# Start-up work moved between the vector and pool engines, and the order of the bias and norm steps at the head of the vector engine's y phase

A Trainium2 kernel in raw Bass, reviewed for correctness before it was run.

## The reference

~~~python
import numpy as np
import jax
import jax.numpy as jnp
def _softmax(x, axis=-1):
    return jax.nn.softmax(x, axis=axis)
def _gelu(x):
    return jax.nn.gelu(x, approximate=True)
def _silu(x):
    return jax.nn.silu(x)
def _sigmoid(x):
    return jax.nn.sigmoid(x)
def _layernorm(x, axis=-1, eps=1e-05):
    m = jnp.mean(x, axis=axis, keepdims=True)
    v = jnp.var(x, axis=axis, keepdims=True)
    return (x - m) / jnp.sqrt(v + eps)
def _scatter_add(tgt, idx, src, axis=0):
    return tgt.at[idx].add(src)
def _segment_sum(src, seg, n):
    return jax.ops.segment_sum(src, seg, n)
kernel_name = 'mk_seq_preln_d2_jaxref_r8_e3ba84'
def setup_inputs(seed: int=0):
    np.random.seed(seed)
    _w = jnp.asarray
    def _L0_attn_setup():
        import jax, jax.numpy as jnp
        import numpy as np
        FEATS = 128
        HEAD = 16
        HEAD_DIM = FEATS // HEAD
        EPS = 1e-12
        def _l2norm(t):
            n = jnp.sqrt(jnp.sum(t * t, axis=-1, keepdims=True))
            return t / jnp.maximum(n, EPS)
        key = jax.random.key(seed)
        ks = jax.random.split(key, 10)
        s = 0.02
        inp = {'x': jax.random.normal(ks[0], (4, 256, FEATS), dtype=jnp.float32), 'Wq': jax.random.normal(ks[1], (FEATS, FEATS), dtype=jnp.float32) * s, 'bq': jnp.zeros((FEATS,), dtype=jnp.float32), 'Wk': jax.random.normal(ks[2], (FEATS, FEATS), dtype=jnp.float32) * s, 'bk': jnp.zeros((FEATS,), dtype=jnp.float32), 'Wv': jax.random.normal(ks[3], (FEATS, FEATS), dtype=jnp.float32) * s, 'bv': jnp.zeros((FEATS,), dtype=jnp.float32), 'Wo': jax.random.normal(ks[4], (FEATS, FEATS), dtype=jnp.float32) * s, 'bo': jnp.zeros((FEATS,), dtype=jnp.float32), 'm': jnp.full((HEAD,), 0.5, dtype=jnp.float32)}
        return inp
    _L0_attn_in = _L0_attn_setup()
    def _L0_ffn_setup():
        import jax, jax.numpy as jnp
        import numpy as np
        DIM = 128
        INTER = 128
        N_EXPERTS = 8
        TOPK = 2
        N_SHARED = 2
        key = jax.random.key(seed)
        ks = jax.random.split(key, 10)
        s = 0.02
        return {'x': jax.random.normal(ks[0], (4, 256, DIM), dtype=jnp.float32), 'gate_w': jax.random.normal(ks[1], (N_EXPERTS, DIM), dtype=jnp.float32) * s, 'gate_bias': jax.random.normal(ks[2], (N_EXPERTS,), dtype=jnp.float32) * s, 'w1': jax.random.normal(ks[3], (N_EXPERTS, INTER, DIM), dtype=jnp.float32) * s, 'w3': jax.random.normal(ks[4], (N_EXPERTS, INTER, DIM), dtype=jnp.float32) * s, 'w2': jax.random.normal(ks[5], (N_EXPERTS, DIM, INTER), dtype=jnp.float32) * s, 'sw1': jax.random.normal(ks[6], (N_SHARED * INTER, DIM), dtype=jnp.float32) * s, 'sw3': jax.random.normal(ks[7], (N_SHARED * INTER, DIM), dtype=jnp.float32) * s, 'sw2': jax.random.normal(ks[8], (DIM, N_SHARED * INTER), dtype=jnp.float32) * s}
    _L0_ffn_in = _L0_ffn_setup()
    def _L1_attn_setup():
        import jax, jax.numpy as jnp
        import numpy as np
        EMBED_DIM = 128
        NUM_HEADS = 16
        HEAD_DIM = EMBED_DIM // NUM_HEADS
        WINDOW_SIZE = 32
        SCALE = 1.0 / np.sqrt(HEAD_DIM)
        def _band_mask(T):
            i = jnp.arange(T)[:, None]
            j = jnp.arange(T)[None, :]
            full = j > i
            band = full & (j >= i - (WINDOW_SIZE - 1))
            return band
        key = jax.random.key(seed)
        kx, kq, kk, kv, ko = jax.random.split(key, 5)
        B, T, C = (2, 256, EMBED_DIM)
        x = jax.random.normal(kx, (B, T, C), dtype=jnp.float32)
        s = 1.0 / np.sqrt(C)
        Wq = jax.random.uniform(kq, (C, C), dtype=jnp.float32, minval=-s, maxval=s)
        Wk = jax.random.uniform(kk, (C, C), dtype=jnp.float32, minval=-s, maxval=s)
        Wv = jax.random.uniform(kv, (C, C), dtype=jnp.float32, minval=-s, maxval=s)
        Wo = jax.random.uniform(ko, (C, C), dtype=jnp.float32, minval=-s, maxval=s)
        return {'x': x, 'Wq': Wq, 'Wk': Wk, 'Wv': Wv, 'Wo': Wo}
    _L1_attn_in = _L1_attn_setup()
    def _L1_ffn_setup():
        import jax, jax.numpy as jnp
        import numpy as np
        import math
        B, L, D = (4, 512, 128)
        F = 512
        E = 16
        CAP_FACTOR = 1.0
        EPS = 1e-05
        key = jax.random.key(seed)
        ks = jax.random.split(key, 8)
        std = 0.02
        return {'x': jax.random.normal(ks[0], (B, L, D), dtype=jnp.float32), 'norm_weight': jnp.ones((D,), dtype=jnp.float32), 'router_weight': jax.random.normal(ks[1], (E, D), dtype=jnp.float32) * std, 'router_bias': jnp.zeros((E,), dtype=jnp.float32), 'fc1_weight': jax.random.normal(ks[2], (E, F, D), dtype=jnp.float32) * std, 'fc1_bias': jnp.zeros((E, F), dtype=jnp.float32), 'fc2_weight': jax.random.normal(ks[3], (E, D, F), dtype=jnp.float32) * std, 'fc2_bias': jnp.zeros((E, D), dtype=jnp.float32)}
    _L1_ffn_in = _L1_ffn_setup()
    _d = {'L0_attn_x': _L0_attn_in['x'], 'L0_attn_Wq': _L0_attn_in['Wq'], 'L0_attn_bq': _L0_attn_in['bq'], 'L0_attn_Wk': _L0_attn_in['Wk'], 'L0_attn_bk': _L0_attn_in['bk'], 'L0_attn_Wv': _L0_attn_in['Wv'], 'L0_attn_bv': _L0_attn_in['bv'], 'L0_attn_Wo': _L0_attn_in['Wo'], 'L0_attn_bo': _L0_attn_in['bo'], 'L0_attn_m': _L0_attn_in['m'], 'L0_ffn_gate_w': _L0_ffn_in['gate_w'], 'L0_ffn_gate_bias': _L0_ffn_in['gate_bias'], 'L0_ffn_w1': _L0_ffn_in['w1'], 'L0_ffn_w3': _L0_ffn_in['w3'], 'L0_ffn_w2': _L0_ffn_in['w2'], 'L0_ffn_sw1': _L0_ffn_in['sw1'], 'L0_ffn_sw3': _L0_ffn_in['sw3'], 'L0_ffn_sw2': _L0_ffn_in['sw2'], 'L1_attn_Wq': _L1_attn_in['Wq'], 'L1_attn_Wk': _L1_attn_in['Wk'], 'L1_attn_Wv': _L1_attn_in['Wv'], 'L1_attn_Wo': _L1_attn_in['Wo'], 'L1_ffn_norm_weight': _L1_ffn_in['norm_weight'], 'L1_ffn_router_weight': _L1_ffn_in['router_weight'], 'L1_ffn_router_bias': _L1_ffn_in['router_bias'], 'L1_ffn_fc1_weight': _L1_ffn_in['fc1_weight'], 'L1_ffn_fc1_bias': _L1_ffn_in['fc1_bias'], 'L1_ffn_fc2_weight': _L1_ffn_in['fc2_weight'], 'L1_ffn_fc2_bias': _L1_ffn_in['fc2_bias']}
    _x0 = _d['L0_attn_x']
    _d['L0_attn_x'] = jax.random.normal(jax.random.fold_in(jax.random.key(seed), 1), (16, 512, 128), dtype=_x0.dtype)
    del _x0
    return _d
def reference(L0_attn_x, L0_attn_Wq, L0_attn_bq, L0_attn_Wk, L0_attn_bk, L0_attn_Wv, L0_attn_bv, L0_attn_Wo, L0_attn_bo, L0_attn_m, L0_ffn_gate_w, L0_ffn_gate_bias, L0_ffn_w1, L0_ffn_w3, L0_ffn_w2, L0_ffn_sw1, L0_ffn_sw3, L0_ffn_sw2, L1_attn_Wq, L1_attn_Wk, L1_attn_Wv, L1_attn_Wo, L1_ffn_norm_weight, L1_ffn_router_weight, L1_ffn_router_bias, L1_ffn_fc1_weight, L1_ffn_fc1_bias, L1_ffn_fc2_weight, L1_ffn_fc2_bias):
    def _L0_attn_ref(x, Wq, bq, Wk, bk, Wv, bv, Wo, bo, m):
        import jax, jax.numpy as jnp
        import numpy as np
        FEATS = 128
        HEAD = 16
        HEAD_DIM = FEATS // HEAD
        EPS = 1e-12
        def _l2norm(t):
            n = jnp.sqrt(jnp.sum(t * t, axis=-1, keepdims=True))
            return t / jnp.maximum(n, EPS)
        b, n, f = x.shape
        def proj(W, bias):
            y = x @ W + bias
            return y.reshape(b, n, HEAD, HEAD_DIM).transpose(0, 2, 1, 3)
        q = _l2norm(proj(Wq, bq))
        k = _l2norm(proj(Wk, bk))
        v = proj(Wv, bv)
        sim = jnp.einsum('bhid,bhjd->bhij', q, k)
        sigma_m = jax.nn.sigmoid(m).reshape(1, HEAD, 1, 1)
        scaling = jnp.asarray(n, dtype=x.dtype) ** sigma_m
        attn = sim / scaling
        out = jnp.einsum('bhij,bhjd->bhid', attn, v)
        out = out.transpose(0, 2, 1, 3).reshape(b, n, f)
        return out @ Wo + bo
    def _L0_ffn_ref(x, gate_w, gate_bias, w1, w3, w2, sw1, sw3, sw2):
        import jax, jax.numpy as jnp
        import numpy as np
        DIM = 128
        INTER = 128
        N_EXPERTS = 8
        TOPK = 2
        N_SHARED = 2
        shape = x.shape
        xt = x.reshape(-1, shape[-1])
        scores = jax.nn.softmax((xt @ gate_w.T).astype(jnp.float32), axis=-1)
        _, idx = jax.lax.top_k(scores + gate_bias, TOPK)
        weights = jnp.take_along_axis(scores, idx, axis=1).astype(x.dtype)
        y = jnp.zeros_like(xt)
        for e in range(N_EXPERTS):
            gate_e = jnp.sum(jnp.where(idx == e, weights, 0.0), axis=1)
            h = jax.nn.silu(xt @ w1[e].T) * (xt @ w3[e].T)
            y = y + gate_e[:, None] * (h @ w2[e].T)
        z = jax.nn.silu(xt @ sw1.T) * (xt @ sw3.T) @ sw2.T
        return (y + z).reshape(shape)
    def _L1_attn_ref(x, Wq, Wk, Wv, Wo):
        import jax, jax.numpy as jnp
        import numpy as np
        EMBED_DIM = 128
        NUM_HEADS = 16
        HEAD_DIM = EMBED_DIM // NUM_HEADS
        WINDOW_SIZE = 32
        SCALE = 1.0 / np.sqrt(HEAD_DIM)
        def _band_mask(T):
            i = jnp.arange(T)[:, None]
            j = jnp.arange(T)[None, :]
            full = j > i
            band = full & (j >= i - (WINDOW_SIZE - 1))
            return band
        B, T, C = x.shape
        H, D = (NUM_HEADS, HEAD_DIM)
        q = jnp.einsum('btc,oc->bto', x, Wq).reshape(B, T, H, D)
        k = jnp.einsum('btc,oc->bto', x, Wk).reshape(B, T, H, D)
        v = jnp.einsum('btc,oc->bto', x, Wv).reshape(B, T, H, D)
        att = jnp.einsum('bqhd,bkhd->bhqk', q, k) * SCALE
        mask = _band_mask(T)
        att = jnp.where(mask[None, None, :, :], -jnp.inf, att)
        att = jax.nn.softmax(att, axis=-1)
        out = jnp.einsum('bhqk,bkhd->bqhd', att, v).reshape(B, T, C)
        return jnp.einsum('btc,oc->bto', out, Wo)
    def _L1_ffn_ref(x, norm_weight, router_weight, router_bias, fc1_weight, fc1_bias, fc2_weight, fc2_bias):
        import jax, jax.numpy as jnp
        import numpy as np
        import math
        B, L, D = (4, 512, 128)
        F = 512
        E = 16
        CAP_FACTOR = 1.0
        EPS = 1e-05
        b, l, d = x.shape
        n_tokens = b * l
        n_experts = router_weight.shape[0]
        capacity = max(1, math.ceil(CAP_FACTOR * n_tokens / n_experts))
        top_k = min(capacity, n_tokens)
        xf = x.reshape(n_tokens, d)
        rms = jnp.sqrt(jnp.mean(xf * xf, axis=-1, keepdims=True) + EPS)
        xn = xf / rms * norm_weight
        logits = xn @ router_weight.T + router_bias
        probs = jax.nn.softmax(logits, axis=-1)
        _, idx = jax.lax.top_k(logits.T, top_k)
        xe = xn[idx]
        h = jnp.einsum('ecd,efd->ecf', xe, fc1_weight) + fc1_bias[:, None, :]
        h = jax.nn.gelu(h, approximate=False)
        y = jnp.einsum('ecf,edf->ecd', h, fc2_weight) + fc2_bias[:, None, :]
        gates = jnp.take_along_axis(probs.T, idx, axis=1)
        flat_idx = idx.reshape(-1)
        contrib = (y * gates[:, :, None]).reshape(-1, d)
        output = jnp.zeros((n_tokens, d), dtype=x.dtype).at[flat_idx].add(contrib)
        gate_sums = jnp.zeros((n_tokens, 1), dtype=x.dtype).at[flat_idx].add(gates.reshape(-1, 1))
        assigned = gate_sums > 0
        output = jnp.where(assigned, output / jnp.where(assigned, gate_sums, 1.0), output)
        return output.reshape(b, l, d)
    x = L0_attn_x
    x = x + _L0_attn_ref(_layernorm(x, axis=-1), L0_attn_Wq, L0_attn_bq, L0_attn_Wk, L0_attn_bk, L0_attn_Wv, L0_attn_bv, L0_attn_Wo, L0_attn_bo, L0_attn_m)
    x = x + _L0_ffn_ref(_layernorm(x, axis=-1), L0_ffn_gate_w, L0_ffn_gate_bias, L0_ffn_w1, L0_ffn_w3, L0_ffn_w2, L0_ffn_sw1, L0_ffn_sw3, L0_ffn_sw2)
    x = x + _L1_attn_ref(_layernorm(x, axis=-1), L1_attn_Wq, L1_attn_Wk, L1_attn_Wv, L1_attn_Wo)
    x = x + _L1_ffn_ref(_layernorm(x, axis=-1), L1_ffn_norm_weight, L1_ffn_router_weight, L1_ffn_router_bias, L1_ffn_fc1_weight, L1_ffn_fc1_bias, L1_ffn_fc2_weight, L1_ffn_fc2_bias)
    return x
_drawn_inputs = setup_inputs
def setup_inputs(seed=0):
    import zlib
    import numpy as np
    out = dict(_drawn_inputs(seed))
    spreads = {'L0_attn_bq': (0.0, 0.414),
     'L0_attn_bk': (0.0, 0.1),
     'L0_attn_bv': (0.0, 0.1),
     'L0_attn_bo': (0.0, 0.1),
     'L0_attn_m': (0.5, 0.6),
     'L1_ffn_norm_weight': (1.0, 0.6),
     'L1_ffn_router_bias': (0.0, 2.0),
     'L1_ffn_fc1_bias': (0.0, 0.465),
     'L1_ffn_fc2_bias': (0.0, 0.304)}
    factors = {'L0_ffn_gate_w': 8.0,
     'L0_ffn_gate_bias': 8.0,
     'L0_ffn_w1': 8.0,
     'L0_ffn_w3': 8.0,
     'L0_ffn_w2': 8.0,
     'L0_ffn_sw1': 4.682,
     'L0_ffn_sw3': 4.79,
     'L0_ffn_sw2': 4.686,
     'L1_attn_Wq': 3.133,
     'L1_attn_Wk': 3.044,
     'L1_ffn_fc1_weight': 3.35}
    for name, (base, spread) in spreads.items():
        noise = np.random.default_rng([zlib.crc32(name.encode()), seed]).standard_normal(out[name].shape)
        drawn = base * np.exp(spread * noise) if base else spread * noise
        out[name] = jnp.asarray(drawn.astype(out[name].dtype))
    for name, factor in factors.items():
        out[name] = (out[name] * factor).astype(out[name].dtype)
    return out
~~~

## The kernel before

This version passed the check below.

Parts that the change does not touch are left out, as marked.

~~~python
import numpy as np
import concourse.bass as bass
import concourse.mybir as mybir
from contextlib import ExitStack
F32, BF16, F16, I32, I16, U16 = (mybir.dt.float32, mybir.dt.bfloat16, mybir.dt.float16, mybir.dt.int32, mybir.dt.int16,
                                 mybir.dt.uint16)
ALU = mybir.AluOpType
ACT = mybir.ActivationFunctionType
X = mybir.AxisListType.X
P = 128
BATCH, SEQ, D = 16, 512, 128
Q = SEQ // P
TOK = BATCH * SEQ
TILES = TOK // P
HEADS, HD = 16, 8
E0, TOPK, SHARED = 8, 2, 2
U0 = E0 + SHARED
E1, FF = 16, 512
CAP = TOK // E1
FC = FF // P
CC = CAP // P
EPS = 1e-5
L2_EPS_SQ = 1e-24
SCALE = float(1.0 / np.sqrt(HD))
MASKED = -1.0e38
PARTS = 3
QK_ROWS = PARTS * PARTS * HD
MX_ROW = QK_ROWS
K_ROWS = QK_ROWS + PARTS
FILLS = HEADS // 2 * 5
ADDED = U0 - 1
ROW = D + E1
GJ = TILES // 8
def build_kernel(nc, a, out):
    ctx = ExitStack()
    with ctx:
        def sb(name, shape, dt=F32):
            return ctx.enter_context(nc.sbuf_tensor(name, shape, dt))
        early = ExitStack()
        def sb1(name, shape, dt=F32):
            return early.enter_context(nc.sbuf_tensor(name, shape, dt))
        def sem(name):
            return ctx.enter_context(nc.semaphore(name))
        qk_parts = nc.dram_tensor("qk_parts", (BATCH, 2, 2 * PARTS - 1, P, SEQ), BF16, kind="Internal").ap()
        xn_rows = nc.dram_tensor("xn_rows", (TOK, ROW), F32, kind="Internal").ap()
        out_rows = out.rearrange("b s d -> (b s) d")
        fa = [ctx.enter_context(nc.psum_tensor(f"fa{i}", [P, 512], F32)) for i in range(3)]
        facc = ctx.enter_context(nc.psum_tensor("facc", [P, 512], F32))
        ba = [ctx.enter_context(nc.psum_tensor(f"ba{i}", [P, 512], F32)) for i in range(3)]
        bo = ctx.enter_context(nc.psum_tensor("bo", [P, 512], F32))
# ... lines 51 to 130 left out
        QT = sb1("QT", [P, HEADS, SEQ], BF16)
        KT = sb1("KT", [P, HEADS, SEQ], BF16)
# ... lines 133 to 150 left out
        W = TOK // 8
# ... lines 152 to 160 left out
        def sb2(name, shape, dt=F32):
            return choice.enter_context(nc.sbuf_tensor(name, shape, dt))
        keys = sb2("keys", [P, W], I32)
        search = ExitStack()
        def sb3(name, shape, dt=F32):
            return search.enter_context(nc.sbuf_tensor(name, shape, dt))
# ... lines 167 to 181 left out
        LT = sb3("LT", [P, W])
# ... lines 183 to 209 left out
        contrib = [sb(f"contrib{i}", [P, CC, D]) for i in range(2)]
        names = """s_wfront s_wexperts s_wback s_cst s_one s_scal s_x s_lnf s_xres s_varf s_rsf s_T1 s_nT1 s_kvq s_kvqe s_sq
            s_kqn s_kvt s_kvm s_qT s_qnT s_kvo s_kvoc s_at0 s_x1 s_x1n s_T2 s_nT2 s_lgm s_lge s_exf s_lgx s_gates
            s_h1 s_h3 s_sil s_hh s_ym s_gd s_x1g s_x2 s_fc
            s_pad s_wqk s_lnb s_varb s_rsb s_T3 s_nT3 s_q s_k s_v s_p1 s_r1 s_p2 s_p3 s_vp s_qkw s_qk0 s_qk1 s_S s_red s_nmp s_nmt
            s_nmT s_mx0 s_mx1 s_st s_exp s_pv s_oT s_tr s_norm s_aTt s_aT s_wo s_x3 s_row s_T4 s_nT4 s_l1 s_l1c
            s_g1x s_g1e s_rowd s_mstep s_x3d s_gn s_gnd
            s_vart s_rst s_rstep s_tc s_rden s_LTt s_cnt s_tot s_sr s_gtc s_gtt s_eqt s_rc s_slT s_slot s_ramp s_hot s_hot_t s_list s_keys s_cand s_cnt3 s_set s_gth s_gthc s_low s_diag s_gatec s_gj s_found s_idx s_quad s_lists s_bc1
            s_cur s_got0 s_got1 s_xet s_xe s_fw0 s_fw1 s_up s_hT s_dn s_ys s_con s_sc s_ec s_fs s_fb""".split()
        S = {n: sem(n) for n in names}
        block = ctx.enter_context(nc.Block())
        FW, EW, BW = 16 * 11, 16 * 3, 16 * 7
# ... lines 222 to 246 left out
        def _(sp):
            sp.dma_start(xin[:], a["L0_attn_x"][0].rearrange("(q p) d -> p q d", p=P)).then_inc(S["s_x"], 16)
            for dst, src in (
                (w_kvq[:, 0:D], a["L0_attn_Wk"]), (w_kvq[:, D:2 * D], a["L0_attn_Wv"]), (w_kvq[:, 2 * D:], a["L0_attn_Wq"]),
                (b_kvq[:, 0:D], bcast_rows(a["L0_attn_bk"], D)), (b_kvq[:, D:2 * D], bcast_rows(a["L0_attn_bv"], D)),
                (b_kvq[:, 2 * D:], bcast_rows(a["L0_attn_bq"], D)),
                (w_o0[:], a["L0_attn_Wo"]), (b_o0[:], bcast_rows(a["L0_attn_bo"], D)), (m_b[:], bcast_rows(a["L0_attn_m"], HEADS)),
                (gate_w[:], a["L0_ffn_gate_w"]), (gate_b[:], bcast_rows(a["L0_ffn_gate_bias"], E0)),
            ):
                sp.dma_start(dst, src).then_inc(S["s_wfront"], 16)
            for dst, src in ((w1, "w1"), (w3, "w3"), (w2, "w2")):
                sp.dma_start(dst[:], a["L0_" + src]).then_inc(S["s_wexperts"], 16)
# ... lines 259 to 271 left out
            def back_dmas(b, half):
                if isinstance(b, int) and b == 0:
                    sp.wait_ge(S["s_pad"], 3)
                else:
                    sp.wait_ge(S["s_st"], FILLS * b - (1 - half) * FILLS // 2)
                    apart(sp)
                heads = slice(half * HEADS // 2, (half + 1) * HEADS // 2)
                for shift in range(PARTS):
                    r = slice(shift * PARTS * HD, (shift + 1) * PARTS * HD)
                    for t, w, part in ((QT, 0, 0), (KT, 1, shift)):
                        rows = qk_parts[b, w, part:part + PARTS].rearrange("c (d h) t -> (c d) h t", h=HEADS)
                        sp.dma_start(t[r, heads], rows[:, heads]).then_inc(S[f"s_qk{half}"], 16)
            def max_dmas(b, half):
                sp.wait_ge(S["s_nmT"], 2 * b + half + 1)
                apart(sp)
                n = HEADS // 2
                for c in range(PARTS):
                    sp.dma_start(QT[MX_ROW + c:MX_ROW + c + 1, half * n:(half + 1) * n], nmT[c * n:(c + 1) * n, half, :])\
# ... lines 290 to 294 left out
            def residual_dmas(b):
                sp.wait_ge(S["s_x3"], b + 1)
                apart(sp)
                x3b = x3[:, b * Q:(b + 1) * Q] if isinstance(b, int) else x3[:, bass.ts(b, Q)]
                sp.dma_start(out_rows[bass.ts(b, SEQ)].rearrange("(q p) c -> p q c", p=P), x3b).then_inc(S["s_x3d"], 16)
            def load_x(b):
# ... lines 301 to 348 left out
                    apart(sp)
                    weights(2 * i + k, k)
            sp.wait_ge(S["s_sc"], 16 * CC * E1)
            sp.wait_ge(S["s_x3d"], 16 * BATCH)
        @block.gpsimd
        def _(pool):
            c = [0]
            def const(ins):
                c[0] += 1
                ins.then_inc(S["s_cst"], 1)
                pool.wait_ge(S["s_cst"], c[0])
            for t in (ident, identb):
                const(pool.memset(t[:], 0.0))
                const(pool.affine_select(t[:], t[:], [[-1, P]], ALU.not_equal, 1.0, base=0, channel_multiplier=1))
            const(pool.memset(mask_q[:], 0.0))
            last_ = mask_q[:, SEQ - P:]
            const(pool.affine_select(last_, last_, [[-1, P]], ALU.is_ge, MASKED, base=0, channel_multiplier=1))
            const(pool.memset(mask_k[:], 0.0))
            const(pool.affine_select(mask_k[:], mask_k[:], [[1, P]], ALU.is_ge, MASKED, base=0, channel_multiplier=-1))
            const(pool.memset(blockdiag[:], 1.0))
            const(pool.affine_select(blockdiag[:], blockdiag[:], [[-HD, HEADS], [0, HD]], ALU.is_ge, 0.0, base=0, channel_multiplier=1))
            const(pool.affine_select(blockdiag[:], blockdiag[:], [[HD, HEADS], [0, HD]], ALU.is_ge, 0.0, base=HD - 1, channel_multiplier=-1))
            const(pool.memset(below[:], 1.0))
            const(pool.affine_select(below[:], below[:], [[1, E0], [-1, E0]], ALU.is_ge, 0.0, base=-1, channel_multiplier=0))
            const(pool.iota(pcol[:], [[1, 1]], base=0, channel_multiplier=1, allow_small_or_imprecise_dtypes=True))
            const(pool.iota(tcol[:], [[1, 8], [8, GJ]], base=0, channel_multiplier=0, allow_small_or_imprecise_dtypes=True))
            pool.memset(mhalf[:], -0.5).then_inc(S["s_one"], 1)
            def power(dst, src, ready, done, count):
                pool.wait_ge(S[ready], count)
                pool.tensor_tensor(dst, src, mhalf[:, 0:src.shape[-1]], ALU.pow).then_inc(S[done], 1)
            def add_gated(f, e):
                pool.wait_ge(S["s_gd"], ADDED * f + e + 1)
                pool.wait_ge(S["s_x1g"], ADDED * f + e)
                pool.tensor_tensor(x1[:], x1[:], gd[:, e % 2], ALU.add).then_inc(S["s_x1g"], 1)
            def max_parts(b, half):
                heads = slice(half * HEADS // 2, (half + 1) * HEADS // 2)
                done = 6 * b + 3 * half
                pool.wait_ge(S["s_red"], FILLS * b + (half + 1) * FILLS // 2)
                apart(pool)
                pool.tensor_copy(nmp[:, half, :, 0], nm[:, :, heads]).then_inc(S["s_mstep"], 1)
                pool.wait_ge(S["s_mstep"], done + 1)
                apart(pool)
                pool.tensor_tensor(nmr[:, :, heads], nm[:, :, heads], nmp[:, half, :, 0], ALU.subtract).then_inc(S["s_mstep"], 1)
                pool.wait_ge(S["s_mstep"], done + 2)
                apart(pool)
                pool.tensor_copy(nmp[:, half, :, 1], nmr[:, :, heads]).then_inc(S["s_mstep"], 1)
                pool.wait_ge(S["s_mstep"], done + 3)
                apart(pool)
                pool.tensor_tensor(nmp[:, half, :, 2], nmr[:, :, heads], nmp[:, half, :, 1], ALU.subtract).then_inc(S["s_nmp"], 1)
            def choice_constants():
                for m in range(1 - GJ, GJ):
                    if m == 1 - GJ:
                        const(pool.memset(same_e[:], 0.0))
                        const(pool.memset(earlier_e[:], 0.0))
                    const(pool.affine_select(same_e[:], same_e[:], [[-1, P]], ALU.not_equal, 1.0, base=E1 * m, channel_multiplier=1))
# ... lines 404 to 415 left out
                pool.wait_ge(S["s_ec"], 13)
                pool.tensor_tensor(digit_by[:], weight[:, :, None].to_broadcast([P, 8, 3]), sides[:, None, :].to_broadcast([P, 8, 3]), ALU.mult)\
                    .then_inc(S["s_ec"], 1)
                pool.wait_ge(S["s_ec"], 14)
                pool.tensor_copy(ahead[:, :, 0], weight[:]).then_inc(S["s_ec"], 1)
                pool.tensor_tensor(ahead[:, :, 1], weight[:], weight[:], ALU.add).then_inc(S["s_ec"], 1)
                pool.wait_ge(S["s_ec"], 16)
                pool.tensor_scalar(ahead[:, :, 2], weight[:], -3.0, 0.5, ALU.mult, ALU.add).then_inc(S["s_ec"], 1)
                pool.iota(lows[:], [[-TILES, 16]], base=0, channel_multiplier=0, allow_small_or_imprecise_dtypes=True).then_inc(S["s_ec"], 1)
                pool.iota(known[:], [[0, 4], [P * TILES + P, 16]], base=-15 * (P * TILES + P), channel_multiplier=0,
                          allow_small_or_imprecise_dtypes=True).then_inc(S["s_ec"], 1)
            def x_phase(f, b, t, g):
                for e in range(U0):
                    if b is not None and e == 6:
                        max_parts(b, 0)
                    if g is not None and e == 3:
                        power(f_rs[:, 0:Q], f_ve[:, 0:Q], "s_varf", "s_rsf", 2 * g + 1)
                    if g is not None and e == 5:
                        pool.wait_ge(S["s_x"], 16 * g + 16)
                        pool.wait_ge(S["s_wfront"], FW)
                        pool.wait_ge(S["s_x1"], g)
                        pool.tensor_tensor(xres[:], xin[:], b_o0[:, None, :].to_broadcast([P, Q, D]), ALU.add).then_inc(S["s_xres"], 1)
                    if f is not None and e >= 2:
                        add_gated(f, e - 2)
                if f is not None:
                    add_gated(f, E0)
                if b is not None:
                    max_parts(b, 1)
            def y_phase(b, f, r, t):
                if r is not None:
                    power(b_rs[:], b_ve[:], "s_varb", "s_rsb", r + 1)
                if r is not None:
                    for w in range(2):
                        pool.wait_ge(S["s_r1"], 2 * r + w + 1)
                        apart(pool)
                        pool.tensor_copy(qkp[:, w, 1], qkr[:, w]).then_inc(S["s_p2"], 1)
                        pool.wait_ge(S["s_p2"], 2 * r + w + 1)
                        pool.tensor_tensor(qkp[:, w, 2], qkr[:, w], qkp[:, w, 1], ALU.subtract).then_inc(S["s_p3"], 1)
                if t is not None:
                    power(t_rs[:], t_ve[:], "s_vart", "s_rst", 2 * t + 1)
                    power(t_rs2[:], t_ve[:], "s_vart", "s_rst", 2 * t + 2)
                if f is not None:
                    power(f_rs[:, 0:Q], f_ve[:, 0:Q], "s_varf", "s_rsf", 2 * f + 2)
                if isinstance(f, int) and f == 0:
                    choice_constants()
            looped(pool, x_phase, y_phase)
            pool.wait_ge(S["s_l1c"], BATCH)
            pool.wait_ge(S["s_rowd"], 16 * BATCH)
            pool.memset(ones[:], 1.0).then_inc(S["s_ec"], 1)
            pool.tensor_copy(tile_of[:], tcol[:, :, :, None].to_broadcast([P, 8, GJ, E1])).then_inc(S["s_ec"], 1)
            def gather(k, c):
                pool.indirect_dma_start(got[k % 2][:, c], None, xn_rows, bass.IndirectOffsetOnAxis(cur[k][:, c:c + 1], 0)).then_inc(S[f"s_got{k % 2}"], 16)
            pool.wait_ge(S["s_cnt3"], 16)
            pool.wait_ge(S["s_slT"], 1)
            pool.memset(found[:, :, :, 16:17], 0.0).then_inc(S["s_ec"], 1)
            pool.wait_ge(S["s_gnd"], 16)
            pool.wait_ge(S["s_x3d"], 16 * BATCH)
# ... lines 473 to 495 left out
        def scores(pe, b, n, by_key):
# ... lines 497 to 506 left out
            for head, blk, col in groups:
                first_ = not diagonal
                if by_key:
                    w = SEQ - blk * P
                    pe.matmul(bank[:, col:col + w], lhsT=KT[0:K_ROWS, head, blk * P:(blk + 1) * P],
                              rhs=QT[0:K_ROWS, head, blk * P:], start=first_, stop=False)
                    diagonal.append(col // P)
                else:
                    w = (blk + 1) * P
                    last = pe.matmul(bank[:, col:col + w], lhsT=QT[0:QK_ROWS, head, blk * P:(blk + 1) * P],
                                     rhs=KT[0:QK_ROWS, head, 0:w], start=first_ or f < 4, stop=f < 4)
                    diagonal.append((col + w) // P - 1)
            n_, step_ = len(diagonal), max(diagonal[-1] - diagonal[0], 1)
            blocks = bank[:].rearrange("p (n k) -> p n k", k=P)[:, diagonal[0]:diagonal[-1] + 1:step_]
            mask = mask_k if by_key else mask_q[:, SEQ - P:]
            if by_key or f == 4:
                last = pe.matmul(blocks, lhsT=identb[:], rhs=mask[:, None, :].to_broadcast([P, n_, P]), start=False, stop=True)
            last.then_inc(S["s_st" if by_key else "s_S"], 1)
        def down_bank(e):
# ... lines 526 to 536 left out
        def _(pe):
# ... lines 538 to 605 left out
            def r_turn(r):
                if isinstance(r, int) and r == 0:
                    pe.wait_ge(S["s_wback"], BW)
                    pe.wait_ge(S["s_wqk"], 2)
# ... lines 610 to 644 left out
            T_STEPS = {1: t_turn, 2: t_out}
# ... lines 646 to 708 left out
            def y_phase(b, f, r, t):
# ... lines 710 to 736 left out
                def if_b(step, *args):
                    if b is not None:
                        step(b, *args)
                def if_f(step, *args):
                    if f is not None:
                        step(f, *args)
# ... lines 743 to 786 left out
                outputs(3)
            pe.wait_ge(S["s_wfront"], FW)
            pe.wait_ge(S["s_one"], 1)
            looped(pe, x_phase, y_phase)
            pe.wait_ge(S["s_gj"], 1)
# ... lines 792 to 806 left out
            for k, part in enumerate((above_at, equal_at)):
                pe.wait_ge(S["s_rc"], k + 1)
                for g in range(8):
                    last = pe.matmul(fa[g // 4][:, (g % 4) * P:(g % 4 + 1) * P], lhsT=part[:, g * P:(g + 1) * P], rhs=ident[:],
                                     start=k == 0 and g % 4 == 0, stop=k == 1 and g % 4 == 3)
            last.then_inc(S["s_slT"], 1)
            lists_of = [ba[0], ba[1], ba[2], bo]
# ... lines 814 to 852 left out
        def _(act):
            def copy(dst, src, ready, n, done):
                act.wait_ge(S[ready], n)
                act.activation(dst, src, ACT.Copy).then_inc(S[done], 1)
            act.wait_ge(S["s_wfront"], FW)
            act.activation(inv_scaling[:], m_b[:], ACT.Exp, scale=-1.0).then_inc(S["s_scal"], 1)
            act.wait_ge(S["s_scal"], 3)
            act.activation(inv_scaling[:], inv_scaling[:], ACT.Exp, scale=-float(np.log(SEQ))).then_inc(S["s_scal"], 1)
            def x_phase(f, b, t, g):
                if f is not None:
                    act.activation(warm[:], m_b[:, 0:1], ACT.Silu)
                for e in range(U0):
                    if f is not None:
                        act.wait_ge(S["s_h1"], U0 * f + e + 1)
                        act.wait_ge(S["s_hh"], U0 * f + max(e - 1, 0))
                        act.activation(sil[:, e % 2], fa[0][:], ACT.Silu).then_inc(S["s_sil"], 1)
                    if f is not None and e >= 2:
                        if e == 2:
                            act.wait_ge(S["s_gates"], f + 1)
# ... lines 872 to 876 left out
                    if t is not None:
                        if e == 1:
                            copy(b_nT[:], bo[:], "s_aTt", t + 1, "s_aT")
                    if b is not None and e == 8:
                        copy(nmT[:, 0], bo[:].bitcast(BF16)[0:PARTS * HEADS // 2, 0:SEQ], "s_nmt", 2 * b + 1, "s_nmT")
                if f is not None:
                    act.wait_ge(S["s_x1g"], ADDED * f + ADDED - 2)
# ... lines 884 to 886 left out
            def y_phase(b, f, r, t):
# ... lines 888 to 899 left out
                if b is not None:
                    copy(nmT[:, 1], bo[:].bitcast(BF16)[0:PARTS * HEADS // 2, 0:SEQ], "s_nmt", 2 * b + 2, "s_nmT")
                if r is not None:
                    copy(b_nT[:], facc[:], "s_T3", r + 1, "s_nT3")
# ... lines 904 to 932 left out
                if r is not None:
                    act.wait_ge(S["s_pv"], 4 * r)
                    copy(vp[:, :, :, 0:HD], facc[:].rearrange("p (q h d) -> p q h d", q=Q, h=HEADS), "s_v", r + 1, "s_vp")
            looped(act, x_phase, y_phase)
            act.wait_ge(S["s_rowd"], 16 * BATCH)
# ... lines 938 to 971 left out
        def _(dve):
# ... lines 973 to 982 left out
                        dve.wait_ge(self.sem, self.b * self.per + self.n)
                        apart(dve)
                def last(self):
                    dve.wait_ge(self.sem, self.b * self.per + self.n)
                    apart(dve)
                def halves(self, op):
                    for half in range(2):
                        if self.paired or half:
                            dve.wait_ge(self.sem, self.b * self.per + self.n - 1)
                            apart(dve)
                        self.n += 1
                        op(slice(half * Q // 2, (half + 1) * Q // 2)).then_inc(self.sem, 1)
                    self.paired = True
                def join(self):
                    self.paired = False
                    dve.wait_ge(self.sem, self.b * self.per + self.n)
                    apart(dve)
            fc, rc, tc = Steps("s_fc", 59), Steps("s_rstep", 8), Steps("s_tc", 11)
            def stats(step, x, st, mv):
                for q in range(Q):
                    step(dve.bn_stats(st[:, q], x[:, q]), q == Q - 1)
                for q in range(Q):
                    step(dve.bn_aggr(mv[:, q], st[:, q]), q == Q - 1)
            def center(dst, x, mv, rs, done):
                for q in range(Q):
                    last = dve.tensor_scalar(dst(q), x[:, q], mv[:, q, 0:1], rs[:, q:q + 1], ALU.subtract, ALU.mult)
                last.then_inc(S[done], 1)
            dve.memset(vp[:], 0.0).then_inc(S["s_pad"], 1)
            dve.memset(KT[64:96], 1.0).then_inc(S["s_pad"], 1)
            dve.wait_ge(S["s_pad"], 2)
            dve.memset(vp[:, :, :, HD:HD + 1], 1.0).then_inc(S["s_pad"], 1)
            dve.wait_ge(S["s_wfront"], FW)
            dve.wait_ge(S["s_scal"], 1)
            dve.tensor_scalar(inv_scaling[:], inv_scaling[:], 1.0, None, ALU.add).then_inc(S["s_scal"], 1)
            dve.wait_ge(S["s_scal"], 2)
            dve.reciprocal(inv_scaling[:], inv_scaling[:]).then_inc(S["s_scal"], 1)
            dve.wait_ge(S["s_scal"], 4)
            dve.wait_ge(S["s_one"], 1)
            dve.tensor_tensor(kv_scale[:], blockdiag[:], inv_scaling[:, :, None].to_broadcast([P, HEADS, HD]), ALU.mult).then_inc(S["s_scal"], 1)
            dve.wait_ge(S["s_scal"], 5)
            def f_norm(f):
                fc.start(f)
                dve.wait_ge(S["s_x"], 16 * f + 16)
                stats(fc, xin, f_st, f_mv)
                dve.tensor_scalar(f_ve[:, 0:Q], f_mv[:, :, 1], EPS, None, ALU.add).then_inc(S["s_varf"], 1)
            def f_center(f):
                dve.wait_ge(S["s_rsf"], 2 * f + 1)
                center(lambda q: f_n[:, q], xin, f_mv, f_rs, "s_lnf")
            def f_bias(f, half):
                for q in range(2 * half, 2 * half + 2):
                    dve.wait_ge(S["s_kvq"], Q * f + q + 1)
                    dve.tensor_tensor(kvq[:, q], fa[(q + 1) % 3][:, 0:3 * D], b_kvq[:], ALU.add).then_inc(S["s_kvqe"], 1)
            def f_l2(f):
                dve.wait_ge(S["s_sq"], f + 1)
                fc.halves(lambda q: dve.tensor_reduce(n2[:, q], sq[:, q].rearrange("p q (g d) -> p (q g) d", d=HD), X, ALU.add))
                fc.halves(lambda q: dve.tensor_scalar(n2[:, q], n2[:, q], L2_EPS_SQ, None, ALU.max))
                fc.halves(lambda q: dve.tensor_scalar(rn[:, q].bitcast(I32), n2[:, q].bitcast(I32), -0.5, float(0x5F3759DF), ALU.mult, ALU.add))
                f_newton(1)
            def f_newton(steps):
                for _ in range(steps):
                    fc.halves(lambda q: dve.scalar_tensor_tensor(rt[:, q], n2[:, q], -0.5, rn[:, q], ALU.mult, ALU.mult))
                    fc.halves(lambda q: dve.tensor_tensor(rt[:, q], rt[:, q], rn[:, q], ALU.mult))
                    fc.halves(lambda q: dve.scalar_tensor_tensor(rn[:, q], rt[:, q], 1.5, rn[:, q], ALU.add, ALU.mult))
            def f_scale(f):
                f_newton(2)
                fc.join()
                for w in range(2):
                    heads = kvq[:, :, 2 * w * D:(2 * w + 1) * D].rearrange("p q (h d) -> p q h d", d=HD)
                    last = dve.tensor_tensor(heads, heads, rn[:, :, w * HEADS:(w + 1) * HEADS, None].to_broadcast([P, Q, HEADS, HD]), ALU.mult)
                last.then_inc(S["s_kqn"], 1)
            def f_kvm(f):
                dve.wait_ge(S["s_kvt"], f + 1)
                dve.tensor_tensor(kvm[:], fa[2][:, 0:P], kv_scale[:].rearrange("p h d -> p (h d)"), ALU.mult).then_inc(S["s_kvm"], 1)
            def f_x1(f):
                dve.wait_ge(S["s_at0"], f + 1)
# ... lines 1058 to 1065 left out
            def f_logits(f):
# ... lines 1067 to 1069 left out
                fc(dve.tensor_reduce(lm[:], lg[:], X, ALU.max))
                dve.tensor_tensor(lg[:], lg[:], lm[:, :, None].to_broadcast([P, Q, E0]), ALU.subtract).then_inc(S["s_lgx"], 1)
            def f_gates(f):
                dve.wait_ge(S["s_exf"], f + 1)
                bc = lambda t, q: t[:, q, :, None].to_broadcast([P, Q // 2, E0, E0])
                fc.halves(lambda q: dve.tensor_reduce(ls[:, q], sc[:, q], X, ALU.add))
                fc.halves(lambda q: dve.reciprocal(ls[:, q], ls[:, q]))
                fc.halves(lambda q: dve.tensor_tensor(sc[:, q], sc[:, q], ls[:, q, None].to_broadcast([P, Q // 2, E0]), ALU.mult))
                fc.halves(lambda q: dve.tensor_tensor(bs[:, q], sc[:, q], gate_b[:, None, :].to_broadcast([P, Q // 2, E0]), ALU.add))
                others = lambda q: bs[:, q, None, :].to_broadcast([P, Q // 2, E0, E0])
                fc.halves(lambda q: dve.tensor_tensor(eq[:, q], others(q), bc(bs, q), ALU.is_equal))
                fc.halves(lambda q: dve.tensor_tensor(gt[:, q], others(q), bc(bs, q), ALU.is_gt))
            def f_rank(f):
                fc.halves(lambda q: dve.tensor_tensor(eq[:, q], eq[:, q], below[:, None].to_broadcast([P, Q // 2, E0, E0]), ALU.mult))
                fc.halves(lambda q: dve.tensor_tensor(gt[:, q], gt[:, q], eq[:, q], ALU.add))
                fc.halves(lambda q: dve.tensor_reduce(rank[:, q], gt[:, q], X, ALU.add))
# ... lines 1086 to 1107 left out
            def norm(b, k):
                dve.wait_ge(S["s_tr"], 4 * b + k + 1)
                o4 = bo[:].rearrange("p (q j r) -> p q j r", q=Q, j=4)
                dve.reciprocal(rden[:], o4[:, :, :, HD]).then_inc(S["s_rden"], 1)
                dve.wait_ge(S["s_rden"], 4 * b + k + 1)
                dve.tensor_tensor(ao[:, :, 4 * k * HD:4 * (k + 1) * HD].rearrange("p q (j d) -> p q j d", d=HD),
                                  o4[:, :, :, 0:HD], rden[:, :, :, None].to_broadcast([P, Q, 4, HD]), ALU.mult).then_inc(S["s_norm"], 1)
            def x3_of(b):
                return x3[:, b * Q:(b + 1) * Q] if isinstance(b, int) else x3[:, bass.ts(b, Q)]
            def t_x3(t):
                dve.wait_ge(S["s_wo"], t + 1)
# ... lines 1119 to 1136 left out
            def t_logits(t):
                dve.wait_ge(S["s_l1"], t + 1)
                lb = logits_flat[:, t * Q:(t + 1) * Q] if isinstance(t, int) else logits_flat[:, bass.ts(t, Q)]
                dve.tensor_tensor(lb, facc[:, 0:Q * E1].rearrange("p (q e) -> p q e", q=Q),
                                  router_b[:, None, :].to_broadcast([P, Q, E1]), ALU.add).then_inc(S["s_l1c"], 1)
            def x_phase(f, b, t, g):
                if b is not None:
# ... lines 1144 to 1147 left out
                for e in range(U0):
                    if f is not None:
                        product(f, e)
                    if t is not None and e == 3:
                        t_x3(t)
                    if g is not None and e == 2:
                        f_norm(g)
                    if g is not None and e == 8:
                        f_center(g)
                    if b is not None:
# ... lines 1158 to 1163 left out
            def r_norm(r):
                rc.start(r)
                if isinstance(r, int) and r == 0:
                    dve.wait_ge(S["s_wback"], BW)
                    for w, t in enumerate((w_q1, w_k1)):
                        dve.tensor_copy(w_qk[:, w], t[:].rearrange("p (h d) -> p d h", d=HD)).then_inc(S["s_wqk"], 1)
                dve.wait_ge(S["s_x2"], r + 1)
                apart(dve)
                stats(rc, x3_of(r), b_st, b_mv)
                dve.tensor_scalar(b_ve[:], b_mv[:, :, 1], EPS, None, ALU.add).then_inc(S["s_varb"], 1)
            def r_center(r):
                dve.wait_ge(S["s_rsb"], r + 1)
                center(lambda q: b_n[:, q], x3_of(r), b_mv, b_rs, "s_lnb")
            def r_rest(r, w):
                dve.wait_ge(S["s_p1"], 2 * r + w + 1)
                dve.tensor_tensor(qkr[:, w], facc[:], qkp[:, w, 0], ALU.subtract).then_inc(S["s_r1"], 1)
            def outputs(b, k):
                dve.wait_ge(S["s_pv"], 4 * b + k + 1)
                dve.tensor_copy(oT[:], bo[:]).then_inc(S["s_oT"], 1)
            def y_phase(b, f, r, t, rest=False):
                def if_b(step, k):
                    if b is not None:
                        step(b, k)
                def if_f(step, *w):
                    if f is not None:
                        step(f, *w)
                def if_r(step, *w):
                    if r is not None:
                        step(r, *w)
                def if_t(step):
                    if t is not None:
                        step(t)
                if not rest:
                    if_r(r_norm)
                    if_f(f_bias, 0)
                    if_r(r_center)
                    if_f(f_bias, 1)
                    return
                fc.b = f
                if_f(f_l2)
                if_r(r_rest, 0)
                if_f(f_scale)
                if_b(outputs, 0)
                if_r(r_rest, 1)
                if_t(t_stats)
                if_b(norm, 0)
                if_f(f_kvm)
                if_t(t_square)
                if_t(t_row)
                if_b(outputs, 1)
                if_b(norm, 1)
                if_f(f_x1)
                if_b(outputs, 2)
                if_t(t_logits)
                if_b(norm, 2)
                if_f(f_logits)
                if_f(f_gates)
                if_f(f_rank)
                if_b(outputs, 3)
            def y_whole(b, f, r, t):
                y_phase(b, f, r, t)
                y_phase(b, f, r, t, True)
            x_phase(None, None, None, 0)
            y_whole(None, 0, None, None)
            x_phase(0, None, None, 1)
            y_whole(None, 1, 0, None)
            x_phase(1, 0, None, 2)
            y_whole(0, 2, 1, None)
            x_phase(2, 1, 0, 3)
            y_phase(1, 3, 2, 0)
            with dve.Fori(2, BATCH - 2) as i:
                y_phase(i - 1, i + 1, i, i - 2, True)
                x_phase(i + 1, i, i - 1, i + 2)
                y_phase(i, i + 2, i + 1, i - 1)
            n = BATCH - 1
            y_phase(n - 2, n, n - 1, n - 3, True)
            x_phase(n, n - 1, n - 2, None)
            y_whole(n - 1, None, n, n - 2)
            x_phase(None, n, n - 1, None)
            y_whole(n, None, None, n - 1)
            x_phase(None, None, n, None)
            y_whole(None, None, None, n)
            dve.wait_ge(S["s_l1c"], BATCH)
            dve.wait_ge(S["s_rowd"], 16 * BATCH)
            dve.tensor_copy(logits_gj[:].rearrange("p g (j e) -> p g j e", j=GJ),
                            logits_flat[:].rearrange("p (j g) e -> p g j e", g=8)).then_inc(S["s_gj"], 1)
            gs = Steps("s_fs", 5)
            gs.start(0)
            gs(dve.tensor_reduce(gmax[:], logits_flat[:], X, ALU.max))
            dve.tensor_tensor(gates1[:], logits_flat[:], gmax[:, :, None].to_broadcast([P, TILES, E1]), ALU.subtract).then_inc(S["s_g1x"], 1)
            ks = Steps("s_keys", 5)
            ks.start(0)
# ... lines 1256 to 1345 left out
            gs(dve.scalar_tensor_tensor(gsum[:], gsum[:], 0.0, gsum[:], ALU.is_le, ALU.add))
            dve.reciprocal(gsum[:], gsum[:]).then_inc(S["s_gn"], 1)
            dve.wait_ge(S["s_gn"], 1)
            dve.tensor_tensor(gates1[:], gates1[:], gsum[:, :, None].to_broadcast([P, TILES, E1]), ALU.mult).then_inc(S["s_gn"], 1)
            dve.wait_ge(S["s_list"], 1)
            for q, bank in enumerate([ba[0], ba[1], ba[2], bo]):
                dve.tensor_tensor(diag[:, q], bank[:, 0:P].rearrange("p (w l e) -> p w l e", w=2, e=4),
                                  own4[:, None, None, :].to_broadcast([P, 2, 16, 4]), ALU.mult).then_inc(S["s_diag"], 1)
            dve.wait_ge(S["s_diag"], 4)
            dve.wait_ge(S["s_ec"], 22)
# ... lines 1356 to 1362 left out
            dve.wait_ge(S["s_idx"], 1)
            dve.tensor_tensor(idx_own[:], idx[:, :, None, :].to_broadcast([P, 4, 4, 16]), own4[:, None, :, None].to_broadcast([P, 4, 4, 16]), ALU.mult)\
               .then_inc(S["s_idx"], 1)
            dve.wait_ge(S["s_quad"], 1)
            dve.tensor_tensor(idx_quad[:], fa[2][:, 0:256].rearrange("p (x l c) -> p x c l", l=4, c=CC),
                              own4[:, None, None, :].to_broadcast([P, E1, CC, 4]), ALU.mult).then_inc(S["s_lists"], 1)
            dve.wait_ge(S["s_lists"], 1)
            dve.tensor_reduce(idx_pc[:], idx_quad[:], X, ALU.add).then_inc(S["s_lists"], 1)
            def dve_expert(e, k, refill=True):
# ... lines 1372 to 1374 left out
                dve.wait_ge(S[f"s_fw{k % 2}"], 24 * (e - k % 2 + 2))
                dve.tensor_tensor(ysum[k % 2][:], ba[2][:].rearrange("p (c d) -> p c d", c=CC), fb2[k % 2][:, None, :].to_broadcast([P, CC, D]), ALU.add)\
                   .then_inc(S["s_ys"], 1)
                dve.wait_ge(S["s_ys"], e + 1)
                dve.wait_ge(S["s_gatec"], e + 1)
                if not isinstance(e, int) or e >= 2:
                    dve.wait_ge(S["s_sc"], 16 * CC * (e - 1))
                    apart(dve)
                dve.tensor_tensor(contrib[k % 2][:], ysum[k % 2][:], gate[k % 2][:, :, None].to_broadcast([P, CC, D]), ALU.mult).then_inc(S["s_con"], 1)
                if refill:
                    dve.wait_ge(S["s_sc"], 16 * CC * e)
# ... lines 1386 to 1419 left out
def kernel(**inputs):
# ... lines 1421 to 1424 left out
    a = {n: nc.dram_tensor("in_" + n, v.shape, mybir.dt.from_np(v.dtype), kind="ExternalInput").ap() for n, v in arrays.items()}
    out = nc.dram_tensor("out", (BATCH, SEQ, D), F32, kind="ExternalOutput").ap()
# ... lines 1427 to 1430 left out
~~~

## The change

The change lets the first layer norm start as soon as the first batch has landed. The `vp` and `KT` padding moves to the pool engine in its first y phase, and the `inv_scaling`/`kv_scale` chain moves behind the vector engine's first x phase. The pool engine now waits for its own `mhalf` constant. At the head of each y phase the vector engine drains the first projection half before the back layer norm, and uses the second half to cover the pool engine's power step.

~~~diff
--- before.py
+++ after.py
@@ -372,8 +372,9 @@
             const(pool.affine_select(below[:], below[:], [[1, E0], [-1, E0]], ALU.is_ge, 0.0, base=-1, channel_multiplier=0))
             const(pool.iota(pcol[:], [[1, 1]], base=0, channel_multiplier=1, allow_small_or_imprecise_dtypes=True))
             const(pool.iota(tcol[:], [[1, 8], [8, GJ]], base=0, channel_multiplier=0, allow_small_or_imprecise_dtypes=True))
             pool.memset(mhalf[:], -0.5).then_inc(S["s_one"], 1)
+            pool.wait_ge(S["s_one"], 1)
             def power(dst, src, ready, done, count):
                 pool.wait_ge(S[ready], count)
                 pool.tensor_tensor(dst, src, mhalf[:, 0:src.shape[-1]], ALU.pow).then_inc(S[done], 1)
             def add_gated(f, e):
@@ -441,8 +442,13 @@
                     add_gated(f, E0)
                 if b is not None:
                     max_parts(b, 1)
             def y_phase(b, f, r, t):
+                if isinstance(f, int) and f == 0:
+                    pool.memset(vp[:], 0.0).then_inc(S["s_pad"], 1)
+                    pool.memset(KT[64:96], 1.0).then_inc(S["s_pad"], 1)
+                    pool.wait_ge(S["s_pad"], 2)
+                    pool.memset(vp[:, :, :, HD:HD + 1], 1.0).then_inc(S["s_pad"], 1)
                 if r is not None:
                     power(b_rs[:], b_ve[:], "s_varb", "s_rsb", r + 1)
                 if r is not None:
                     for w in range(2):
@@ -1006,21 +1012,8 @@
             def center(dst, x, mv, rs, done):
                 for q in range(Q):
                     last = dve.tensor_scalar(dst(q), x[:, q], mv[:, q, 0:1], rs[:, q:q + 1], ALU.subtract, ALU.mult)
                 last.then_inc(S[done], 1)
-            dve.memset(vp[:], 0.0).then_inc(S["s_pad"], 1)
-            dve.memset(KT[64:96], 1.0).then_inc(S["s_pad"], 1)
-            dve.wait_ge(S["s_pad"], 2)
-            dve.memset(vp[:, :, :, HD:HD + 1], 1.0).then_inc(S["s_pad"], 1)
-            dve.wait_ge(S["s_wfront"], FW)
-            dve.wait_ge(S["s_scal"], 1)
-            dve.tensor_scalar(inv_scaling[:], inv_scaling[:], 1.0, None, ALU.add).then_inc(S["s_scal"], 1)
-            dve.wait_ge(S["s_scal"], 2)
-            dve.reciprocal(inv_scaling[:], inv_scaling[:]).then_inc(S["s_scal"], 1)
-            dve.wait_ge(S["s_scal"], 4)
-            dve.wait_ge(S["s_one"], 1)
-            dve.tensor_tensor(kv_scale[:], blockdiag[:], inv_scaling[:, :, None].to_broadcast([P, HEADS, HD]), ALU.mult).then_inc(S["s_scal"], 1)
-            dve.wait_ge(S["s_scal"], 5)
             def f_norm(f):
                 fc.start(f)
                 dve.wait_ge(S["s_x"], 16 * f + 16)
                 stats(fc, xin, f_st, f_mv)
@@ -1193,12 +1186,12 @@
                 def if_t(step):
                     if t is not None:
                         step(t)
                 if not rest:
+                    if_f(f_bias, 0)
                     if_r(r_norm)
-                    if_f(f_bias, 0)
+                    if_f(f_bias, 1)
                     if_r(r_center)
-                    if_f(f_bias, 1)
                     return
                 fc.b = f
                 if_f(f_l2)
                 if_r(r_rest, 0)
@@ -1223,8 +1216,17 @@
             def y_whole(b, f, r, t):
                 y_phase(b, f, r, t)
                 y_phase(b, f, r, t, True)
             x_phase(None, None, None, 0)
+            dve.wait_ge(S["s_wfront"], FW)
+            dve.wait_ge(S["s_scal"], 1)
+            dve.tensor_scalar(inv_scaling[:], inv_scaling[:], 1.0, None, ALU.add).then_inc(S["s_scal"], 1)
+            dve.wait_ge(S["s_scal"], 2)
+            dve.reciprocal(inv_scaling[:], inv_scaling[:]).then_inc(S["s_scal"], 1)
+            dve.wait_ge(S["s_scal"], 4)
+            dve.wait_ge(S["s_one"], 1)
+            dve.tensor_tensor(kv_scale[:], blockdiag[:], inv_scaling[:, :, None].to_broadcast([P, HEADS, HD]), ALU.mult).then_inc(S["s_scal"], 1)
+            dve.wait_ge(S["s_scal"], 5)
             y_whole(None, 0, None, None)
             x_phase(0, None, None, 1)
             y_whole(None, 1, 0, None)
             x_phase(1, 0, None, 2)
~~~

## The check

The check is the build for the chip, then a run in the instruction-level simulator with its race detector on. The run must end, and the outputs must be finite and agree with the reference within bounds. The ways it can end:

A. it passes
B. a data race: two accesses to the same memory (SBUF, PSUM or DRAM) that nothing orders, a PSUM bank conflict among them
C. a semaphore race: a wait that different increments can meet, or an increment or clear that is not ordered with a wait and can change what the wait sees
D. deadlock or hang: instructions wait on each other for ever, whether the build finds the cycle, the simulator stops, or the run times out
E. NaN or inf turns up in an output or on the way
F. wrong values: finite, but they differ from the reference by more than the check allows
G. a read of memory that was never written or still holds another tile's data, or an access out of bounds
H. the build refuses the kernel: no space, an operand or instruction that the hardware rules do not allow, or a check of the builder such as low-precision accumulation
I. the chip stops the program with an error

## The review, before the run

**DVE order at the head of `y_phase` (least trusted).** The old order was `r_norm, f_bias(0), r_center, f_bias(1)`. The new order is `f_bias(0), r_norm, f_bias(1), r_center`.
- `f_bias(1)` waits for `s_kvq` at `Q * f + 3` and `Q * f + 4`. It now stands before the `s_lnb` increment that PE's back transpose presumably waits for.
- If PE transposed `b_n` between projections 2 and 3, PE would wait for `s_lnb` and DVE for `s_kvq`, for ever. The old order tolerated that PE order; the new one does not.
- PE's y phase is not shown. The old order already proves that projections 0 and 1 precede the `b_n` transpose, because `f_bias(0)` stood before `r_center`.
- The projections rotate over `fa[(q + 1) % 3]`, that is fa1, fa2, fa0, fa1. Only q=3 reuses a bank, and the q=0 drain that frees it is in `f_bias(0)`. A plain loop over q on PE therefore needs nothing from `r_center`.
- `r_norm` needs `s_x2`, which DVE orders before it. For r=0 it also needs `s_wback`. Neither depends on `f_bias`.

**Data hazards of that reorder.** Each `f_bias` read of `fa` waits for PE's `s_kvq`. The old contents of `kvq` are read by PE, earlier in its own order, and by the square step that `f_l2` already awaited through `s_sq`. `r_center` still waits for `s_rsb`. `fc` is not used in `f_bias`, and `rc.start(r)` stays inside `r_norm`. No count changes.

**`mhalf`.** Formerly `power` was covered through DVE, which waited for `s_one` before `f_norm(0)` raised `s_varf`. That cover is gone, and the added `pool.wait_ge(S["s_one"], 1)` replaces it.

**`vp`.**
- The pool engine clears it, waits for `s_pad` at 2, then writes column HD.
- The first other writer is ACT's copy into `vp[:, :, :, 0:HD]` for r=0. It waits for `s_v`, which follows the back norm, which needs `s_rsb` from the pool's `power(b_rs…)` at r=0.
- That power runs in `y_phase(None, 1, 0, None)`, one y phase after the memsets, so the clear is ordered before the copy.
- The ones column is disjoint from ACT's columns. PE's use for b=0 follows the `s_qk` DMAs, which SP issues after `s_pad` at 3.

**`KT[64:96]`.** Rows 72 to 74 must be one (`MX_ROW` is 72, `K_ROWS` is 75), and the DMAs overwrite rows 64 to 71. `back_dmas` for b=0 waits for `s_pad` at 3 in both halves. There are three increments, all from the pool engine, once, under `isinstance(f, int) and f == 0`. `choice_constants` already uses that test, so the branch is reached once.

**Start-up deadlock.**
- DVE's first x phase needs `s_x` at 16, then `s_rsf` at 1.
- The pool engine gives `s_rsf` after its constants and `s_varf`. Its later `xres` step needs `s_x`, `s_wfront` and `s_x1` at 0.
- None of these needs ACT, which sits at `s_scal` 3 until DVE reaches the moved block.
- The `s_scal` chain is unchanged: ACT 1, DVE 2 and 3, ACT 4, DVE 5.

**`kv_scale`, `blockdiag`, weights.** The moved block stands before `y_whole(None, 0, None, None)`, so it precedes the first `f_kvm`. `blockdiag` is complete before `s_one`, because each constant waits for `s_cst`. The first x phase on DVE reads only `xin`, its own statistics and the pool engine's `f_rs`. DVE waits for `s_wfront` before its first read of `b_kvq` or `gate_b`.

**Legality and numerics.** The pool engine already runs memsets on `identb` and on a strided `found` slice, and it touches no PSUM here. The arithmetic and the values written are unchanged.

The one open question is the hidden PE order. The new DVE order fits a PE that finishes its four projections before turning `b_n`, which is the natural reading of the bank rotation.

A 70%, B 5%, C 2%, D 17%, E 1%, F 2%, G 1%, H 1%, I 1%.

Forecast: A

## The result

The version failed with a data race.

~~~text
RaceCondition: Serialization hazard (Pool instruction with Q7 core 4 writing SBUF partitions 64-79 then Pool instruction with Q7 core 0 writing SBUF partitions 64-79): the earlier instruction is Pool instruction #24 and engine Pool is only synchronized with Pool instructions through #21 when the current instruction issues; two Q7 cores both reading, or both writing, the same 16 SBUF partitions at the same time can corrupt data and hang the Pool engine (seen on trn2 hardware). Make the Pool engine wait for the earlier instruction's completion before it issues the current one.
Earlier instruction:
I-439 :  PL Memset out=[dt.float32@vp_set:[[2048, 128], [1, 2048]]] mode=Const constant=0  update:S[s_pad]++1
Current instruction:
I-440 :  PL Memset out=[dt.bfloat16@KT_set+524288:[[8192, 32], [1, 8192]]] mode=Const constant=16256  update:S[s_pad]++1
~~~

## The repair

A later version passed the same check. Against the failing version:

~~~diff
--- before.py
+++ after.py
@@ -439,21 +439,23 @@
                     if f is not None and e >= 2:
                         add_gated(f, e - 2)
                 if f is not None:
                     add_gated(f, E0)
                 if b is not None:
                     max_parts(b, 1)
             def y_phase(b, f, r, t):
                 if isinstance(f, int) and f == 0:
                     pool.memset(vp[:], 0.0).then_inc(S["s_pad"], 1)
+                    pool.wait_ge(S["s_pad"], 1)
                     pool.memset(KT[64:96], 1.0).then_inc(S["s_pad"], 1)
                     pool.wait_ge(S["s_pad"], 2)
                     pool.memset(vp[:, :, :, HD:HD + 1], 1.0).then_inc(S["s_pad"], 1)
+                    pool.wait_ge(S["s_pad"], 3)
                 if r is not None:
                     power(b_rs[:], b_ve[:], "s_varb", "s_rsb", r + 1)
                 if r is not None:
                     for w in range(2):
                         pool.wait_ge(S["s_r1"], 2 * r + w + 1)
                         apart(pool)
                         pool.tensor_copy(qkp[:, w, 1], qkr[:, w]).then_inc(S["s_p2"], 1)
                         pool.wait_ge(S["s_p2"], 2 * r + w + 1)
                         pool.tensor_tensor(qkp[:, w, 2], qkr[:, w], qkp[:, w, 1], ALU.subtract).then_inc(S["s_p3"], 1)
~~~

## Which parts matter

Each of these was run through the same check:

- only the part of the repair at lines 448 to 448 (from `pool.memset(KT[64:96], 1.0).then_inc(S["s_pad"], 1)`) of the failing version: passed the check
- only the part of the repair at lines 451 to 451 (from `if r is not None:`) of the failing version: failed with a data race, as before

## Why

**The fault.** It lies in two neighbouring instructions that the change moved from the vector engine to the pool engine:

`pool.memset(vp[:], 0.0).then_inc(S["s_pad"], 1)`
`pool.memset(KT[64:96], 1.0).then_inc(S["s_pad"], 1)`

No wait stands between them. The first wait, `pool.wait_ge(S["s_pad"], 2)`, comes after both.

The two tensors are separate, so no byte is written twice. What is shared is a group of 16 SBUF partitions. The first memset covers 128 partitions, `[[2048, 128], [1, 2048]]`, and the tool has core 4 writing partitions 64-79 of it.

The second starts at partition 64: the offset is 524288 = 64 × 8192, and it covers 32 partitions. There the tool has core 0 writing 64-79. The message thus shows that the tool counts the share of a core from the instruction's own start partition.

The order of events follows from the Trainium skill, page "GPSIMD Engine Reference": a core begins the next Pool instruction as soon as its own share of the previous one is done. Core 0 finishes partitions 0-15 of `vp` and goes on to partitions 64-79 of `KT`. Nothing guarantees that core 4 has finished partitions 64-79 of `vp`. By the same rule, core 5 and core 1 would meet on partitions 80-95; the message names only the first pair.

**The numbers in the message.** The `vp` memset is Pool instruction #24, and the engine is synchronized only through #21. If `looped` calls the pool phases as the vector engine's code does, the first x phase issues two Pool instructions after `mhalf`: the `power` on `f_rs` and the `xres` add. Counting back, `mhalf` is then #21, which is what the added `pool.wait_ge(S["s_one"], 1)` waits for. `looped` itself is left out, and counted from the front `mhalf` is only the sixteenth printed Pool instruction, so the numbering takes in something not shown; this is a fit and not a proof.

**The repair.** It adds two waits. The run of parts decides between them.

- `pool.wait_ge(S["s_pad"], 1)` before the `KT` memset passes alone. The only earlier increment of `s_pad` is the `vp` memset, so the wait holds Pool until all cores have completed it. This is a cure, since it creates the missing order, and it is the remedy the message asks for.
- `pool.wait_ge(S["s_pad"], 3)` after the third memset, tried alone, fails with the same race. It stands after both offending instructions and cannot order them. The check does not need it.

The third memset, on `vp[:, :, :, HD:HD + 1]`, was already held by the wait for 2.

**Not involved.** The reorder of `f_bias`, `r_norm` and `r_center`, the moved `inv_scaling`/`kv_scale` block and the `mhalf` wait are untouched by the repair, and they stand in the versions that passed.

**Not settled.** No run shows how long the two cores' writes would overlap, or whether any value would come out wrong.

## On a chip

The tool message says that two Q7 cores both writing the same 16 partitions can corrupt data and hang the Pool engine, and that this was seen on trn2 hardware, so by that text the fault is real on a chip. The skill page on GPSIMD supports the missing barrier between consecutive Pool instructions, but the harm it reports as measured is a stale read and not this write against write. No chip run of this kernel is shown.

## The review in hindsight

The review forecast A and gave B 5%. It checked `vp` and `KT[64:96]` against their later writers and readers on ACT, PE and SP. It never set the two Pool memsets against each other.

The gap shows beside this sentence, which is true in itself: "The pool engine already runs memsets on `identb` and on a strided `found` slice, and it touches no PSUM here." That closes legality only. Nowhere does the review ask whether a back-to-back pair which passed on the vector engine is still ordered on the pool engine.

The code gave two signs. The `identb` memset goes through `const`, which waits after every instruction with `pool.wait_ge(S["s_cst"], c[0])`, while the new pair has no such wait. And `KT[64:96]` is the only operand among the printed Pool instructions whose slice starts above partition 0, so its split over cores deserved a question. The skill page alone, read as a fixed map from core to partition, would not have settled that question; the missing wait was visible without it.

The place named least trusted, the `f_bias` reorder, was sound: the repaired version keeps it and passes.

## What to carry to other kernels

When instructions move from the vector engine to the pool engine, check each moved instruction against every Pool instruction not yet known to be complete when it issues, the neighbouring one first, because the eight Q7 cores are not ordered against each other by program order. Compare start partitions as well as bytes: an instruction starting at partition 64 put core 0 on partitions that core 4 might still be writing for the instruction before, in another tensor. Here a wait on the first instruction's own completion, placed between the two, removed the reported race; a wait after the pair did not.
